# A change to a kernel

A Trainium2 kernel in Tile for eight cores. Each change is traced through the code before it is run; then its result is given, and at the end why.

## The inputs

From the reference program:

~~~python
kernel_name = 'mk_early_fusion_d1_tok_img1024_r4_37cdb2'
~~~

The reference program's inputs, by name, type and shape, before any split over the cores:

~~~text
x: bfloat16 [4, 5, 128, 128]
txt: bfloat16 [4, 512, 256]
L0_tok_W: bfloat16 [320, 256]
L0_tok_gamma: bfloat16 [256]
L0_attn_norm_w: bfloat16 [256]
L0_attn_Wq: bfloat16 [256, 1024]
L0_attn_Wkv: bfloat16 [256, 2048]
L0_attn_Wout: bfloat16 [1024, 256]
L0_attn_Wg: bfloat16 [256, 16]
L0_ffn_gate_w: bfloat16 [256, 8]
L0_ffn_w1: bfloat16 [8, 256, 1024]
L0_ffn_w2: bfloat16 [8, 1024, 256]
~~~

## The kernel

This version passes the check below.

~~~python
from contextlib import ExitStack
import concourse.bass as bass
import concourse.tile as tile
from concourse import mybir
from concourse.libnrt import PhysicalAddress, logical_to_physical_core_id
from concourse.masks import make_identity
from concourse.replica_groups import get_dma_mask_from_physical
BF = mybir.dt.bfloat16
FH = mybir.dt.float16
F32 = mybir.dt.float32
ACTF = mybir.ActivationFunctionType
ALU = mybir.AluOpType
AX = mybir.AxisListType
PSUM = bass.MemoryType.PSUM
ORDERED = {mybir.EngineType.PE, mybir.EngineType.DVE, mybir.EngineType.Activation}
POOL = mybir.EngineType.Pool
SP = mybir.EngineType.SP
P = 128
NT = 6
NCORES = 8
SLOTS = 192
EPS = 1e-5
RMS_EPS = 1.1920928955078125e-07
CHUNKS = ((0, 2), (2, 4), (4, 6))
SHIFT, SAFE_MIN, SAFE_MAX = 18.0, 1e-30, 1e30
SCORE = 100.0
def input_shard_spec():
    b = ("core_a", "core_b")
    return {
        "x": (b, None, None, None),
        "txt": (b, None, None),
        "L0_attn_Wq": (None, "hbm"),
        "L0_attn_Wout": ("hbm", None),
        "L0_attn_Wg": (None, "hbm"),
        "L0_ffn_w1": ("hbm", None, None),
        "L0_ffn_w2": ("hbm", None, None),
    }
def on_act(e, j):
    return j < NT - 1 or e != 2
def in_turn(*steps):
    steps = list(steps)
    while steps:
        for step in list(steps):
            try:
                next(step)
            except StopIteration:
                steps.remove(step)
def rank_of(arm):
    return arm.logical % NCORES
def route(arm, rank):
    logical = arm.logical - arm.logical % NCORES + rank
    phys = logical_to_physical_core_id(logical, arm.node_id_4, trn_type="TRN2")
    pa = PhysicalAddress.from_phys(phys, node_id=arm.node_id_4)
    return pa.pnc, pa.rid, get_dma_mask_from_physical(int(arm) % 128, phys)
def kernel(tc: tile.TileContext, ins: dict, outs: list) -> None:
    with ExitStack() as est:
        Kernel(tc, ins, outs[0], est).run()
class Kernel:
    def __init__(self, tc, ins, out, est):
        self.tc, self.nc, self.ins, self.out, self.est = tc, tc.nc, ins, out, est
        self.cp = est.enter_context(tc.tile_pool(name="const", bufs=1))
        self.wp = est.enter_context(tc.tile_pool(name="work", bufs=3))
        self.groups = [list(range(NCORES))]
    def run(self):
        tc, cp = self.tc, self.cp
        self.recv = cp.tile([P, NT, 256], FH, name="recv")
        self.recv2 = cp.tile([P, NT, 256], FH, name="recv2")
        self.fin = cp.tile([P, 4, NT, 256], BF, name="fin")
        self.flags = cp.tile([P, NCORES, 16], F32, name="flags")
        self.nc.vector.memset(self.recv2[:].rearrange("p j c -> p (j c)").bitcast(F32), 0.0)
        shared = [self.recv[:], self.recv2[:], self.fin[:], self.flags[:]]
        self.true_max = False
        with tc.collective(replica_groups=self.groups, shared_outs=shared, sems=NT + 2 * len(CHUNKS) + 1) as cc:
            self.cc = cc
            self.loads()
            self.consts()
            self.layer()
        unsafe = self.nc.values_load(self.flag[0:1, 0:1], min_val=0, max_val=1)
        with tc.If(unsafe > 0):
            self.again()
    def again(self):
        tc, nc, cp = self.tc, self.nc, self.cp
        self.true_max = True
        self.unlimit = cp.tile([P, 1], F32, name="unlimit")
        nc.vector.reciprocal(out=self.unlimit[:], in_=self.limit[:])
        nc.vector.tensor_scalar(out=self.unlimit[:], in0=self.unlimit[:], scalar1=0.125, scalar2=None, op0=ALU.mult)
        self.headsel = cp.tile([8, 8, P], BF, name="headsel")
        nc.gpsimd.memset(self.headsel[:], 1.0)
        nc.gpsimd.affine_select(
            out=self.headsel[:], in_=self.headsel[:], compare_op=ALU.is_equal, fill=0.0, base=0,
            pattern=[[-1, 8], [0, P]], channel_multiplier=1,
        )
        shared = [self.recv[:], self.recv2[:], self.fin[:]]
        with tc.collective(replica_groups=self.groups, shared_outs=shared, sems=NT + 2 * len(CHUNKS)) as cc:
            self.cc = cc
            self.layer()
    def layer(self):
        tc = self.tc
        with tc.tile_pool(name="ps_a", bufs=4, space=PSUM) as self.sp, tc.tile_pool(
            name="ps_m", bufs=2, space=PSUM
        ) as self.mp, tc.tile_pool(name="ps_g", bufs=2, space=PSUM) as self.gp:
            with tc.tile_pool(name="pt", bufs=22) as self.ptp:
                if not self.true_max:
                    self.alloc()
                with tc.manual_schedule(engines=ORDERED):
                    self.stages()
            with tc.tile_pool(name="ep", bufs=1, reuse_waits="tile") as ep:
                self.moe(ep)
    def stages(self):
        fast = not self.true_max
        groups = [(i, g) for i in range(NT) for g in range(i + 1)]
        slots = [[] for _ in range(len(groups) + 12)]
        for i in range(NT):
            first, last = i * (i + 1) // 2, i * (i + 1) // 2 + i
            for slot, step, args in (
                (first + (i + 2) // 2, self.values, (i, 0)),
                (last + 1, self.values, (i, 1)),
                (last + 3, self.turn_values, (i,)),
                (last + 4, self.project, (i,)),
                (last + 8, self.residual, (i,)),
                (last + 9, self.turn_residual, (i,)),
                (last + 10, self.gate, (i,)),
                (last + 11, self.keys, (i,)),
                (last + 13, self.turn_keys, (i,)),
                (last + 14, self.keep_keys, (i,)),
            ):
                if slot < len(groups) - 2:
                    slots[slot].insert(0 if i == NT - 1 else len(slots[slot]), (step, args))
        self.blk = [{} for _ in range(NT)]
        self.kept = {}
        if fast:
            self.tokens()
        else:
            self.scores(*groups[0])
            self.scores(*groups[1])
        for n in range(len(groups)):
            if n + 2 < len(groups):
                self.scores(*groups[n + 2])
            in_turn(*(step(*args) for step, args in slots[n]))
            if fast and n == 4:
                self.late_consts()
        self.tail()
    def tail(self):
        l = NT - 1
        c = [self.compare(j) for j in range(NT)]
        v, g3, k3, t3 = self.values(l, 1), self.gate(l - 2), self.keys(l - 2), self.turn_keys(l - 2)
        tv, pj = self.turn_values(l, 6), self.project(l)
        r4, tr4, g4 = self.residual(l - 1), self.turn_residual(l - 1, 2), self.gate(l - 1, 4)
        k4, t4 = self.keys(l - 1), self.turn_keys(l - 1, 12)
        r5, tr5, g5, k5, t5 = self.residual(l), self.turn_residual(l), self.gate(l), self.keys(l), self.turn_keys(l, 12)
        n = [self.count(j, 4 if j == l - 1 else 0) for j in range(l)]
        f0, f1 = self.finish(0), self.finish(1)
        x0, x1 = self.gather(0, 6), self.gather(1)
        def go(*steps):
            for step in steps:
                next(step, None)
        hn = [self.normal(j) for j in range(NT)]
        go(c[0], c[0], v, self.keep_keys(l - 3), g3, v, g3, v, g3, v)
        go(c[0], c[0], c[1], c[1])
        go(tv, k3, k3, k3, tv)
        go(c[1], c[1], t3, c[2], pj, self.keep_keys(l - 2), hn[0], c[2], r4, pj)
        go(tr4, r4, tr4, r4, r4, c[2], c[2])
        go(n[0], g4, g4, n[0], n[0], n[0], hn[1])
        go(c[3], g4, n[1], n[1], n[1], n[1], c[3], c[3], c[3], hn[2])
        go(k4, k4, k4, t4, r5, tr5, self.keep_keys(l - 1), r5, tr5, r5, r5, c[4], g5, n[2], g5, n[2], n[2], n[2])
        go(g5, c[4], c[4], hn[3])
        go(k5, k5, k5, t5, c[4], n[3], hn[4], self.keep_keys(l))
        go(c[5], n[3], n[3], n[3], c[5])
        go(hn[5], n[4], n[4], n[4], n[4], f0, f0, f0)
        go(*([f0] * NT), c[5])
        self.last = c[5]
        warm = self.wp.tile([P, 1], F32, name="warm")
        self.nc.scalar.activation(out=warm[:], in_=self.kept["G", l][0][:, 1, 3:4], func=ACTF.Gelu)
        u0 = self.up(0)
        go(x0, f1, x0, f1, f1, f1, f1, f1, x0, *([f1] * NT), u0, u0, c[5], x1, u0, x1, u0, x1)
        in_turn(self.up(1))
        if not self.true_max:
            self.send_check()
    def bank(self, pool, name, spins, dtype=F32):
        ps = pool.tile([P, 512], F32, name=name)
        for _ in range(spins):
            self.nc.tensor.matmul(
                ps[:, 0:256], lhsT=self.ident[:], rhs=self.w16["q"][:, 0, 0:256], start=True, stop=True
            )
        return ps[:].bitcast(dtype)
    def limiter(self):
        nc, cp, wp = self.nc, self.cp, self.wp
        ps = self.mp.tile([P, 2], F32, name="misc")
        nc.tensor.matmul(ps[:], lhsT=self.onesf[:], rhs=self.squares[:], start=True, stop=True)
        tot = wp.tile([P, 2], F32, name="tot")
        nc.vector.tensor_copy(out=tot[:], in_=ps[:])
        prod = wp.tile([P, 1], F32, name="prod")
        nc.vector.tensor_scalar(
            out=prod[:], in0=tot[:, 0:1], scalar1=tot[:, 1:2], scalar2=1e-30, op0=ALU.mult, op1=ALU.add
        )
        nc.gpsimd.tensor_tensor(out=prod[:], in0=prod[:], in1=self.mhalf[:, 0:1], op=ALU.pow)
        self.limit = cp.tile([P, 1], F32, name="limit")
        nc.vector.tensor_scalar(
            out=self.limit[:], in0=prod[:], scalar1=32.0 * SCORE, scalar2=1.0, op0=ALU.mult, op1=ALU.min
        )
    def send_check(self):
        nc, wp, cc = self.nc, self.wp, self.cc
        l = self.lall[:].rearrange("p i h -> p (i h)")
        ok = wp.tile([P, 2, NT * 8], F32, name="ok")
        nc.vector.tensor_scalar(out=ok[:, 0], in0=l, scalar1=1.0 / SAFE_MAX, scalar2=None, op0=ALU.is_ge)
        nc.vector.scalar_tensor_tensor(
            out=ok[:, 1], in0=l, scalar=1.0 / SAFE_MIN, in1=ok[:, 0], op0=ALU.is_le, op1=ALU.mult
        )
        mine = wp.tile([P, 16], F32, name="mine")
        nc.vector.memset(mine[:], 0.0)
        nc.vector.tensor_reduce(out=mine[:, 0:1], in_=ok[:, 1], axis=AX.X, op=ALU.min)
        nc.vector.scalar_tensor_tensor(
            out=mine[:, 0:1], in0=self.limit[:], scalar=1.0, in1=mine[:, 0:1], op0=ALU.is_ge, op1=ALU.mult
        )
        cc.remote_dma_broadcast_einops(
            self.flags[:], mine[:], remote_sem=cc.sems[NT + 2 * len(CHUNKS)], repeat="R p f -> S p R f"
        )
    def read_check(self):
        nc, cp, wp, cc = self.nc, self.cp, self.wp, self.cc
        cc.wait_inc(cc.sems[NT + 2 * len(CHUNKS)], 16, acquire=[self.flags[:]])
        ok = wp.tile([P, 1], BF, name="okall")
        nc.vector.tensor_reduce(out=ok[:], in_=self.flags[:, :, 0], axis=AX.X, op=ALU.min)
        ps = self.gp.tile([1, 1], F32, name="post")
        nc.tensor.matmul(ps[:], lhsT=ok[:], rhs=self.ones[:, 0:1], start=True, stop=True)
        self.flag = cp.tile([1, 1], mybir.dt.int32, name="flag")
        nc.vector.tensor_scalar(out=self.flag[:], in0=ps[:], scalar1=P - 0.5, scalar2=None, op0=ALU.is_lt)
    def minus_max(self, i):
        nc, wp, tok, nb = self.nc, self.wp, slice(i * P, (i + 1) * P), i + 1
        neg = wp.tile([P, 8], BF, name="neg")
        for h in range(8):
            m, r = h // 2, slice(64 * (h % 2), 64 * (h % 2) + 64)
            mx = wp.tile([P, 3], F32, name="rowmax")
            nc.vector.memset(mx[:], -3.0e38)
            for c in range(0, i, 4):
                n = min(4, i - c) * P
                ps = self.sp.tile([P, 512], F32, name="sps")
                nc.tensor.matmul(
                    ps[:, 0:n], lhsT=self.qT[r, m, tok], rhs=self.kT[r, m, c * P : c * P + n], start=True, stop=True
                )
                nc.vector.tensor_reduce(out=mx[:, c // 4 : c // 4 + 1], in_=ps[:, 0:n], axis=AX.X, op=ALU.max)
            ps = self.sp.tile([P, P], F32, name="sps")
            nc.tensor.matmul(ps[:], lhsT=self.qT[r, m, tok], rhs=self.kT[r, m, tok], start=True, stop=True)
            own = wp.tile([P, P], F32, name="diag")
            nc.vector.tensor_copy(out=own[:], in_=ps[:])
            nc.gpsimd.affine_select(
                out=own[:], in_=own[:], compare_op=ALU.is_ge, fill=-3.0e38, base=0, pattern=[[-1, P]],
                channel_multiplier=1,
            )
            nc.vector.tensor_reduce(out=mx[:, 2:3], in_=own[:], axis=AX.X, op=ALU.max)
            nc.vector.tensor_reduce(out=neg[:, h : h + 1], in_=mx[:], axis=AX.X, op=ALU.max, negate=True)
        ps = self.mp.tile([8, P], BF, name="misc")
        nc.tensor.transpose(ps[:], neg[:], self.identb[:])
        rows = wp.tile([8, P], BF, name="negT")
        nc.vector.tensor_copy(out=rows[:], in_=ps[:])
        return rows
    def loads(self):
        nc, ins, cp = self.nc, self.ins, self.cp
        x = ins["x"]
        self.x3 = x3 = cp.tile([40, 2048], BF, name="x3")
        def image(c, eng):
            eng.dma_start(
                out=x3[c * 8 : (c + 1) * 8, :].rearrange("p (i w) -> p i w", i=16),
                in_=x[0, c].rearrange("(i p) w -> p i w", p=8),
            )
        self.txt_sb = cp.tile([P, 4, 256], BF, name="txt_sb")
        nc.gpsimd.dma_start(out=self.txt_sb[:], in_=ins["txt"][0].rearrange("(j p) d -> p j d", p=P))
        self.tokw = cp.tile([40, 8, 256], BF, name="tokw")
        nw = cp.tile([P, 2], BF, name="nw")
        self.gamma = cp.tile([P, 256], BF, name="gamma")
        wq = cp.tile([P, 2, 512], BF, name="wq")
        wk = cp.tile([P, 2, 512], BF, name="wk")
        wv = cp.tile([P, 2, 512], BF, name="wv")
        wg = cp.tile([P, 2, 8], BF, name="wg")
        wkv = ins["L0_attn_Wkv"].rearrange("(k p) d -> p k d", p=P)
        nc.scalar.dma_start(out=self.tokw[:], in_=ins["L0_tok_W"].rearrange("(k q) d -> k q d", q=8))
        for c in range(5):
            image(c, (nc.sync, nc.scalar)[c % 2])
        nc.sync.dma_start(out=nw[:], in_=ins["L0_attn_norm_w"].rearrange("(k p) -> p k", p=P))
        nc.sync.dma_start(out=wq[:], in_=ins["L0_attn_Wq"].rearrange("(k p) d -> p k d", p=P))
        para = nc.scalar.partition_id() % 2
        nc.scalar.dma_start(out=wk[:], in_=wkv[:, :, bass.ds(para * 512, 512)])
        nc.sync.dma_start(
            out=self.gamma[:], in_=ins["L0_tok_gamma"][:].unsqueeze(0).broadcast_to([P, 256])
        )
        nc.scalar.dma_start(out=wv[:], in_=wkv[:, :, bass.ds(para * 512 + 1024, 512)])
        par = nc.sync.partition_id() % 2
        nc.gpsimd.dma_start(out=wg[:], in_=ins["L0_attn_Wg"].rearrange("(k p) d -> p k d", p=P))
        self.warm = cp.tile([P, 1], F32, name="warm0")
        nc.vector.memset(self.warm[:], 0.0)
        self.nw, self.nwf = nw, cp.tile([P, 2], F32, name="nwf")
        self.raw = {"q": wq, "k": wk, "v": wv, "g": wg}
        self.w16 = {n: cp.tile([P, 2, 8 if n == "g" else 512], FH, name="w16" + n) for n in "qkvg"}
        self.squares = cp.tile([P, 2], F32, name="squares")
        self.wo = cp.tile([P, 4, 256], BF, name="wo")
        nc.sync.dma_start(out=self.wo[:], in_=ins["L0_attn_Wout"].rearrange("(k p) d -> p k d", p=P))
        self.gw = cp.tile([P, 2, 8], BF, name="gw")
        gwv = ins["L0_ffn_gate_w"].rearrange("(k p) d -> p k d", p=P)
        nc.sync.dma_start(out=self.gw[:, :, 0:4], in_=gwv[:, :, bass.ds(par * 4, 4)])
        nc.sync.dma_start(out=self.gw[:, :, 4:8], in_=gwv[:, :, bass.ds(4 - par * 4, 4)])
        self.w1 = cp.tile([P, 4, 2, 1024], BF, name="w1")
        self.w2 = cp.tile([P, 4, 8, 256], BF, name="w2")
        for e in range(4):
            nc.sync.dma_start(out=self.w1[:, e], in_=ins["L0_ffn_w1"][e].rearrange("(k p) h -> p k h", p=P))
            nc.sync.dma_start(out=self.w2[:, e], in_=ins["L0_ffn_w2"][e].rearrange("(k p) c -> p k c", p=P))
    def fold(self, name):
        nc = self.nc
        src, dst = self.raw[name], self.w16[name]
        for k in range(2):
            w = self.nwf[:, k : k + 1]
            if name in "qv":
                nc.scalar.activation(out=dst[:, k], in_=src[:, k], func=ACTF.Copy, scale=w)
            else:
                eng = nc.vector if name == "k" else nc.gpsimd
                eng.tensor_scalar(out=dst[:, k], in0=src[:, k], scalar1=w, scalar2=None, op0=ALU.mult)
    def square(self, name):
        sq, n = self.wp.tile([P, 2, 256], FH, name="sq"), "qk".index(name)
        self.nc.scalar.activation(
            out=sq[:], in_=self.w16[name][:, :, ::2], func=ACTF.Square, accum_out=self.squares[:, n : n + 1]
        )
    def consts(self):
        nc, cp = self.nc, self.cp
        self.mhalf = cp.tile([P, 4], F32, name="mhalf")
        nc.gpsimd.memset(self.mhalf[:], -0.5)
        self.onesf = cp.tile([P, P], F32, name="onesf")
        nc.gpsimd.memset(self.onesf[:], 1.0)
        self.ident = cp.tile([P, P], FH, name="ident")
        make_identity(nc, self.ident[:])
        self.vv = cp.tile([P, NT, 8, 65], FH, name="vv")
        nc.gpsimd.memset(self.vv[:, :, :, 64:65], 2.0)
        self.kk = cp.tile([P, NT, 2, 4, 32], FH, name="kk")
        nc.vector.memset(self.kk[:], 1.0)
        nc.gpsimd.memset(self.kk[:, :, 1, :, 2:4], -1.0)
        self.kT2 = cp.tile([P, 2, NT * P], FH, name="kT2")
        tie = cp.tile([P, 2, 4, 32], BF, name="tie")
        nc.gpsimd.memset(tie[:], 2.0**-16)
        pidx = cp.tile([P, 4], F32, name="pidx")
        nc.gpsimd.iota(pidx[:], [[0, 4]], base=0, channel_multiplier=1, allow_small_or_imprecise_dtypes=True)
        for n, sign in ((0, 1.0), (1, -1.0)):
            nc.gpsimd.tensor_scalar(
                out=tie[:, n, :, n], in0=pidx[:], scalar1=sign * 2.0**-16, scalar2=None, op0=ALU.mult
            )
        self.tie = tie
        self.tieT = cp.tile([P, 2, P], BF, name="tieT")
        self.mean256 = cp.tile([P, P], BF, name="mean256")
        nc.gpsimd.memset(self.mean256[:], 1.0 / 256)
        self.identb = cp.tile([P, P], BF, name="identb")
        make_identity(nc, self.identb[:])
        self.iota = cp.tile([P, SLOTS], BF, name="iota")
        nc.gpsimd.iota(
            self.iota[:], [[1, SLOTS]], base=0, channel_multiplier=0, allow_small_or_imprecise_dtypes=True
        )
        self.alpha = cp.tile([P, NT, 4], F32, name="alpha")
        self.beta = cp.tile([P, NT, 4], F32, name="beta")
        nc.gpsimd.memset(self.alpha[:], 0.5)
        for j in range(NT):
            rows = [
                (64.0 * (j + 1) if on_act(e, j) else 0.0) - 1.0
                + sum(64 if on_act(e, k) else 128 for k in range(j + 1, NT))
                for e in range(4)
            ]
            for e in range(4):
                if not on_act(e, j):
                    nc.gpsimd.memset(self.alpha[:, j, e : e + 1], 1.0)
            for v in sorted(set(rows)):
                where = [e for e in range(4) if rows[e] == v]
                step = where[1] - where[0] if len(where) > 1 else 1
                if where == list(range(where[0], where[-1] + 1, step)):
                    nc.gpsimd.memset(self.beta[:, j, where[0] : where[-1] + 1 : step], v)
                else:
                    for e in where:
                        nc.gpsimd.memset(self.beta[:, j, e : e + 1], v)
        self.ones = cp.tile([P, 2], BF, name="ones")
        nc.gpsimd.memset(self.ones[:, 0:1], 1.0)
        nc.gpsimd.memset(self.ones[:, 1:2], 0.5)
    def norm_stats(self, srcs, name, bias, scale):
        nc, wp, n = self.nc, self.wp, len(srcs)
        mv = wp.tile([P, n, 2], F32, name=name + "_mv")
        st = wp.tile([P, n, 6], F32, name=name + "_st")
        for k, src in enumerate(srcs):
            nc.vector.bn_stats(out=st[:, k], in_=src)
        for k in range(n):
            nc.vector.bn_aggr(out=mv[:, k], in_=st[:, k])
        ve = wp.tile([P, n], F32, name=name + "_ve")
        nc.vector.tensor_scalar(out=ve[:], in0=mv[:, :, 1], scalar1=scale, scalar2=bias, op0=ALU.mult, op1=ALU.add)
        rs = wp.tile([P, n], F32, name=name + "_rs")
        nc.gpsimd.tensor_tensor(out=rs[:], in0=ve[:], in1=self.mhalf[:, 0:n], op=ALU.pow)
        return [(mv[:, k, 0:1], rs[:, k : k + 1]) for k in range(n)]
    def mean_var(self, src, name, mv=None):
        nc, wp = self.nc, self.wp
        st = wp.tile([P, 6], F32, name=name + "_st")
        nc.vector.bn_stats(out=st[:], in_=src)
        if mv is None:
            mv = wp.tile([P, 2], F32, name=name + "_mv")[:]
        nc.vector.bn_aggr(out=mv, in_=st[:])
        return mv
    def normalize(self, out, src, mean, rstd):
        self.nc.vector.tensor_scalar(
            out=out, in0=src, scalar1=mean, scalar2=rstd, op0=ALU.subtract, op1=ALU.mult
        )
    def transpose2(self, dst, src, pool, name):
        nc = self.nc
        tp = pool.tile([P, 2, P], FH, name=name)
        for k in range(2):
            nc.tensor.transpose(tp[:, k], src[:, k * P : (k + 1) * P], self.ident[:])
        nc.vector.tensor_copy(out=dst, in_=tp[:])
    def tokens(self):
        nc, cp = self.nc, self.cp
        h0i = cp.tile([P, 2, 256], F32, name="h0i")
        self.h0 = [h0i[:, 0], h0i[:, 1]] + [self.txt_sb[:, j] for j in range(4)]
        x3v = self.x3[:].rearrange("k (n q) -> k n q", q=8)
        hps, T = [], range(2, NT)
        for j in range(2):
            hp = self.sp.tile([P, 256], F32, name="sps")
            for q in range(8):
                nc.tensor.matmul(
                    hp[:], lhsT=x3v[:, j * P : (j + 1) * P, q], rhs=self.tokw[:, q], start=q == 0, stop=q == 7
                )
            hps.append(hp)
        nc.scalar.activation(out=self.warm[:], in_=self.warm[:], func=ACTF.Exp)
        nc.scalar.copy(out=self.nwf[:], in_=self.nw[:])
        stats = self.norm_stats([self.h0[j] for j in T], "ln1", RMS_EPS * EPS, 1.0 + RMS_EPS)
        self.fold("q")
        self.square("q")
        mv0 = self.image_mean(hps[0])
        xn = [self.centred(self.h0[j], *stats[j - 2]) for j in (2, 3)]
        self.fold("k")
        self.square("k")
        self.fold("v")
        self.fold("g")
        st0 = self.image_stats(*mv0)
        self.turn(2, xn[0])
        mv1 = self.image_mean(hps[1])
        self.turn(3, xn[1])
        self.limiter()
        self.qkv(2)
        x0 = self.centred(mv0[1][:], *st0[:2])
        xn += [self.centred(self.h0[j], *stats[j - 2]) for j in (4, 5)]
        self.turn(0, x0)
        st1 = self.image_stats(*mv1)
        self.qkv(3)
        self.turn(4, xn[2])
        self.qkv(0)
        x1 = self.centred(mv1[1][:], *st1[:2])
        self.turn(5, xn[3])
        self.scores(0, 0)
        self.qkv(4)
        self.turn(1, x1)
        self.qkv(5)
        self.qkv(1)
        self.scores(1, 0)
        for j, (mv, st) in enumerate(((mv0, st0), (mv1, st1))):
            nc.gpsimd.tensor_scalar(out=h0i[:, j], in0=mv[1][:], scalar1=st[2], scalar2=None, op0=ALU.mult)
    def late_consts(self):
        nc, cp = self.nc, self.cp
        gps = self.mp.tile([P, 8], F32, name="misc")
        for k in range(2):
            nc.tensor.matmul(gps[:], lhsT=self.mean256[:], rhs=self.gw[:, k], start=k == 0, stop=k == 1)
        self.gwc = cp.tile([P, 2, 8], FH, name="gwc")
        for k in range(2):
            nc.vector.tensor_tensor(out=self.gwc[:, k], in0=self.gw[:, k], in1=gps[:], op=ALU.subtract)
        tp = self.mp.tile([P, 2, P], BF, name="misc")
        for n in range(2):
            nc.tensor.transpose(tp[:, n], self.tie[:, n].rearrange("p e c -> p (e c)"), self.identb[:])
        nc.vector.tensor_copy(out=self.tieT[:], in_=tp[:])
    def image_mean(self, hp):
        nc, wp = self.nc, self.wp
        mv = self.mean_var(hp[:], "tok")
        u = wp.tile([P, 256], F32, name="u")
        nc.vector.scalar_tensor_tensor(
            out=u[:], in0=hp[:], scalar=mv[:, 0:1], in1=self.gamma[:], op0=ALU.subtract, op1=ALU.mult
        )
        ve = wp.tile([P, 2], F32, name="tok_ve")
        nc.vector.tensor_scalar(out=ve[:, 0:1], in0=mv[:, 1:2], scalar1=EPS, scalar2=None, op0=ALU.add)
        t = wp.tile([P, 1], F32, name="tok_t")
        nc.vector.tensor_scalar(
            out=t[:], in0=mv[:, 1:2], scalar1=RMS_EPS * EPS, scalar2=RMS_EPS * EPS * EPS, op0=ALU.mult, op1=ALU.add
        )
        return t, u, ve
    def image_stats(self, t, u, ve):
        nc, wp = self.nc, self.wp
        mu = self.mean_var(u[:], "tokg")
        nc.vector.scalar_tensor_tensor(
            out=ve[:, 1:2], in0=mu[:, 1:2], scalar=1.0 + RMS_EPS, in1=t[:], op0=ALU.mult, op1=ALU.add
        )
        rs = wp.tile([P, 2], F32, name="tok_rs")
        nc.gpsimd.tensor_tensor(out=rs[:], in0=ve[:], in1=self.mhalf[:, 0:2], op=ALU.pow)
        return mu[:, 0:1], rs[:, 1:2], rs[:, 0:1]
    def centred(self, src, mean, rs):
        xn = self.wp.tile([P, 256], FH, name="xn", bufs=4)
        self.normalize(xn[:], src, mean, rs)
        return xn
    def turn(self, j, xn):
        self.transpose2(self.xT[:, :, j * P : (j + 1) * P], xn, self.mp, "misc")
    def alloc(self):
        cp = self.cp
        self.xT = cp.tile([P, 2, NT * P], FH, name="xT")
        self.qT = cp.tile([P, 4, NT * P], FH, name="qT")
        self.kT = cp.tile([P, 4, NT * P], FH, name="kT")
        self.gtanh = cp.tile([P, NT, 8], F32, name="gtanh")
        self.lall = cp.tile([P, NT, 8], F32, name="lall")
        self.own = cp.tile([P, NT, 256], FH, name="own")
        self.hn = cp.tile([P, NT, 256], FH, name="hn")
        self.h1 = cp.tile([P, NT, 256], FH, name="h1")
        self.oh = cp.tile([P, NT, 4, SLOTS], FH, name="oh")
        self.xin = cp.tile([P, 4, 2, SLOTS], FH, name="xin")
        self.hTe = cp.tile([P, 4, 8, SLOTS], FH, name="hTe")
        self.rank = cp.tile([P, 4, NT], F32, name="rank")
    def qkv(self, i):
        nc, tok = self.nc, slice(i * P, (i + 1) * P)
        for name, dst in (("q", self.qT), ("k", self.kT)):
            ps = self.sp.tile([P, 4, P], F32, name="sps")
            w = self.w16[name]
            for m in range(4):
                for k in range(2):
                    nc.tensor.matmul(
                        ps[:, m], lhsT=w[:, k, m * P : (m + 1) * P], rhs=self.xT[:, k, tok], start=k == 0, stop=k == 1
                    )
            if name == "q":
                nc.scalar.mul(out=dst[:, :, tok], in_=ps[:], mul=self.limit[:])
            else:
                nc.vector.tensor_copy(out=dst[:, :, tok], in_=ps[:])
        ps = self.sp.tile([P, 512], F32, name="sps")
        for k in range(2):
            nc.tensor.matmul(ps[:], lhsT=self.xT[:, k, tok], rhs=self.w16["v"][:, k], start=k == 0, stop=k == 1)
        copy = nc.vector.tensor_copy if i < 2 else nc.scalar.copy
        copy(out=self.vv[:, i, :, 0:64], in_=ps[:].rearrange("p (h d) -> p h d", h=8))
        gp = self.mp.tile([P, 8], F32, name="misc")
        for k in range(2):
            nc.tensor.matmul(gp[:], lhsT=self.xT[:, k, tok], rhs=self.w16["g"][:, k], start=k == 0, stop=k == 1)
        nc.scalar.activation(out=self.gtanh[:, i], in_=gp[:], func=ACTF.Tanh, scale=0.5)
    def scores(self, i, g):
        nc, nb = self.nc, i + 1
        if g == 0:
            self.rows = self.minus_max(i) if self.true_max else None
        rows = self.rows
        shift, scale = (0.0, self.unlimit[:]) if self.true_max else (-SHIFT, 0.125)
        sps = [self.sp.tile([P, 4, P], F32, name="sps") for _ in range(2)]
        diag = []
        for s in range(4):
            m, j = divmod(4 * g + s, nb)
            if j == i:
                diag.append(s)
            for hh in range(2):
                r = slice(64 * hh, 64 * hh + 64)
                nc.tensor.matmul(
                    sps[hh][:, s], lhsT=self.kT[r, m, j * P : (j + 1) * P], rhs=self.qT[r, m, i * P : (i + 1) * P],
                    start=True, stop=rows is None,
                )
                if rows is not None:
                    nc.tensor.matmul(
                        sps[hh][:, s], lhsT=self.headsel[:, 2 * m + hh], rhs=rows[:], start=False, stop=True
                    )
        for hh in range(2):
            pt = self.ptp.tile([P, 4, P], BF, name="pt")
            nc.scalar.activation(out=pt[:], in_=sps[hh][:], func=ACTF.Exp, scale=scale, bias=shift)
            if diag:
                step = diag[1] - diag[0] if len(diag) > 1 else 1
                v = pt[:, diag[0] : diag[-1] + 1 : step]
                nc.gpsimd.affine_select(
                    out=v, in_=v, compare_op=ALU.is_ge, fill=0.0, base=0,
                    pattern=[[0, len(diag)], [1, P]], channel_multiplier=-1,
                )
            for s in range(4):
                m, j = divmod(4 * g + s, nb)
                self.blk[i][2 * m + hh, j] = pt[:, s]
    def values(self, i, half):
        nc, wp, blk, b0 = self.nc, self.wp, self.blk[i], 4 * half
        if half == 0:
            self.kept["osb", i] = wp.tile([P, 8, 64], FH, name="osb")
        osb = self.kept["osb", i]
        last = i == NT - 1 and half
        ops = (self.sp if last else self.mp).tile([P, 4, 65], F32, name="sps" if last else "misc")
        for hh in range(4):
            for j in range(i + 1):
                nc.tensor.matmul(
                    ops[:, hh], lhsT=blk[b0 + hh, j], rhs=self.vv[:, j, b0 + hh], start=j == 0, stop=j == i
                )
        yield
        rl = self.lall[:, i, b0 : b0 + 4]
        nc.vector.reciprocal(out=rl, in_=ops[:, :, 64])
        yield
        sc = wp.tile([P, 4], F32, name="sc")
        nc.vector.scalar_tensor_tensor(
            out=sc[:], in0=self.gtanh[:, i, b0 : b0 + 4], scalar=1.0, in1=rl, op0=ALU.add, op1=ALU.mult
        )
        yield
        nc.vector.tensor_tensor(
            out=osb[:, b0 : b0 + 4], in0=ops[:, :, 0:64], in1=sc[:].unsqueeze(2).broadcast_to([P, 4, 64]),
            op=ALU.mult,
        )
    def turn_values(self, i, spins=0):
        nc = self.nc
        tps = self.bank(self.mp, "misc", spins, FH)[:, 0:512].rearrange("p (k q) -> p k q", k=4)
        of = self.kept.pop(("osb", i))[:].rearrange("p h d -> p (h d)")
        for k in range(4):
            nc.tensor.transpose(tps[:, k], of[:, k * P : (k + 1) * P], self.ident[:])
        yield
        oT = self.kept["oT", i] = self.wp.tile([P, 4, P], FH, name="oT")
        nc.vector.tensor_copy(out=oT[:], in_=tps)
    def project(self, i):
        nc, cc, oT = self.nc, self.cc, self.kept.pop(("oT", i))
        wps = self.mp.tile([P, 256], F32, name="misc")
        for k in range(4):
            nc.tensor.matmul(wps[:], lhsT=oT[:, k], rhs=self.wo[:, k], start=k == 0, stop=k == 3)
        yield
        nc.vector.scalar_tensor_tensor(
            out=self.own[:, i], in0=self.h0[i], scalar=0.5, in1=wps[:], op0=ALU.mult, op1=ALU.add
        )
        for arm in self.tc.SwitchCoreId([POOL]):
            pid, rid, mask = route(arm, rank_of(arm) ^ 1)
            cc.remote_dma(
                self.recv[:, i], self.own[:, i], remote_sem=cc.sems[i], pid=pid, routing_id=rid, dma_engine_mask=mask
            )
    def residual(self, i):
        nc, wp, cc = self.nc, self.wp, self.cc
        cc.wait_inc(cc.sems[i], 16, acquire=[self.recv[:, i]])
        h1 = self.h1[:, i]
        nc.vector.tensor_tensor(out=h1, in0=self.own[:, i], in1=self.recv[:, i], op=ALU.add)
        yield
        st = wp.tile([P, 6], F32, name="ln2_st")
        nc.vector.bn_stats(out=st[:], in_=h1)
        yield
        mv = wp.tile([P, 2], F32, name="ln2_mv", bufs=NT)
        nc.vector.bn_aggr(out=mv[:], in_=st[:])
        yield
        ve = wp.tile([P, 1], F32, name="ln2_ve")
        nc.vector.tensor_scalar(out=ve[:], in0=mv[:, 1:2], scalar1=EPS, scalar2=None, op0=ALU.add)
        rs = wp.tile([P, 1], F32, name="ln2_rs", bufs=NT)
        nc.gpsimd.tensor_tensor(out=rs[:], in0=ve[:], in1=self.mhalf[:, 0:1], op=ALU.pow)
        self.kept["ln2", i] = rs[:]
        self.kept["norm", i] = mv[:, 0:1], rs[:]
    def turn_residual(self, i, spins=0):
        nc = self.nc
        tp = self.bank(self.gp, "post", spins, FH)[:, 0:256].rearrange("p (k q) -> p k q", k=2)
        for k in range(2):
            nc.tensor.transpose(tp[:, k], self.h1[:, i, k * P : (k + 1) * P], self.ident[:])
        yield
        hT = self.kept["hT", i] = self.wp.tile([P, 2, P], FH, name="hT")
        nc.vector.tensor_copy(out=hT[:], in_=tp)
    def gate(self, i, spins=0):
        nc, wp = self.nc, self.wp
        hT = self.kept.pop(("hT", i))
        gp = self.bank(self.gp, "post", spins)[:, 0:8]
        for k in range(2):
            nc.tensor.matmul(gp, lhsT=hT[:, k], rhs=self.gwc[:, k], start=k == 0, stop=k == 1)
        yield
        mx = wp.tile([P, 1], F32, name="mx")
        nc.vector.tensor_reduce(out=mx[:], in_=gp, axis=AX.X, op=ALU.max, negate=True)
        yield
        rs = self.kept.pop(("ln2", i))
        nb = wp.tile([P, 1], F32, name="nb")
        nc.vector.tensor_tensor(out=nb[:], in0=mx[:], in1=rs, op=ALU.mult)
        ex = wp.tile([P, 8], F32, name="ex")
        se = wp.tile([P, 1], F32, name="se")
        nc.scalar.activation(out=ex[:], in_=gp, func=ACTF.Exp, scale=rs, bias=nb[:], accum_out=se[:])
        self.kept["ex", i] = ex, se
    def keys(self, i):
        nc, wp = self.nc, self.wp
        ex, se = self.kept.pop(("ex", i))
        rse = wp.tile([P, 1], F32, name="rse")
        nc.vector.reciprocal(out=rse[:], in_=se[:])
        yield
        flat = self.kk[:, i].rearrange("p n e c -> p (n e c)")
        hi, lo = (flat[:, c : c + 252].rearrange("p (n r) -> p n r", n=2)[:, :, 0:97:32] for c in (2, 3))
        full = wp.tile([P, 4], F32, name="full")
        for dst, src in ((hi, ex[:, 0:4].unsqueeze(1).broadcast_to([P, 2, 4])), (full[:], ex[:, 0:4])):
            nc.vector.tensor_scalar(
                out=dst, in0=src, scalar1=rse[:], scalar2=2.0**14, op0=ALU.mult, op1=ALU.mult
            )
        yield
        nc.vector.tensor_tensor(
            out=lo, in0=full[:].unsqueeze(1).broadcast_to([P, 2, 4]), in1=hi, op=ALU.subtract
        )
    def turn_keys(self, i, spins=0):
        nc = self.nc
        tp = self.bank(self.gp, "post", spins, FH)[:, 0:256].rearrange("p (k q) -> p k q", k=2)
        self.kept["keys", i] = tp
        for n in range(2):
            nc.tensor.transpose(tp[:, n], self.kk[:, i, n].rearrange("p e c -> p (e c)"), self.ident[:])
        yield
    def keep_keys(self, i):
        self.nc.vector.tensor_copy(
            out=self.kT2[:, :, i * P : (i + 1) * P], in_=self.kept.pop(("keys", i))
        )
        yield
    def normal(self, i):
        self.normalize(self.hn[:, i], self.h1[:, i], *self.kept.pop(("norm", i)))
        yield
    def gather(self, e, spins=0):
        nc = self.nc
        ps = self.bank(self.gp, "post", spins)[:, 0 : 2 * SLOTS].rearrange("p (k s) -> p k s", k=2)
        for cb in range(2):
            for j in range(NT):
                nc.tensor.matmul(
                    ps[:, cb], lhsT=self.hn[:, j, cb * P : (cb + 1) * P], rhs=self.oh[:, j, e],
                    start=j == 0, stop=j == NT - 1,
                )
            yield
        nc.vector.tensor_copy(out=self.xin[:, e], in_=ps)
    def compare(self, j):
        nc, wp, n = self.nc, self.wp, (j + 1) * P
        pieces = [(c0, min(n, c0 + 512)) for c0 in range(0, n, 512)]
        racc = wp.tile([P, len(pieces), 4], F32, name=f"racc{len(pieces)}")
        G = [wp.tile([P, NT * P], BF, name="G", bufs=8) for _ in range(4)]
        self.kept["G", j] = racc, G
        for e in (0, 1, 3, 2) if j == NT - 1 else range(4):
            for x, (c0, c1) in enumerate(pieces):
                rows, trow = slice(32 * e, 32 * e + 4), slice(32 * e, 32 * e + 2)
                w, last = c1 - c0, c1 == n
                dps = self.sp.tile([P, 512], F32, name="sps")
                nc.tensor.matmul(
                    dps[:, 0:w], lhsT=self.kT2[rows, 0, j * P : (j + 1) * P], rhs=self.kT2[rows, 1, c0:c1],
                    start=True, stop=not last, tile_position=(32 * e, 0),
                )
                if last:
                    nc.tensor.matmul(
                        dps[:, w - P : w], lhsT=self.tieT[trow, 0], rhs=self.tieT[trow, 1], start=False, stop=True,
                        tile_position=(32 * e, 0),
                    )
                acc = racc[:, x, e : e + 1]
                if on_act(e, j):
                    nc.scalar.activation(
                        out=G[e][:, c0:c1], in_=dps[:, 0:w], func=ACTF.Sign, bias=2.0**-60, accum_out=acc
                    )
                else:
                    nc.vector.tensor_scalar(
                        out=G[e][:, c0:c1], in0=dps[:, 0:w], scalar1=0.0, scalar2=0.0, op0=ALU.is_ge, op1=ALU.add,
                        accum_out=acc,
                    )
            yield
    def count(self, j, spins=0):
        nc, wp = self.nc, self.wp
        racc, G = self.kept.pop(("G", j))
        if j:
            cs = self.bank(self.mp, "misc", spins)[:, 0 : 4 * NT].rearrange("p (e i) -> p e i", e=4)
            for e in range(4):
                k = 1 if on_act(e, j) else 0
                for i in range(j):
                    nc.tensor.matmul(
                        cs[:, e, i : i + 1], lhsT=G[e][:, i * P : (i + 1) * P], rhs=self.ones[:, k : k + 1],
                        start=True, stop=True,
                    )
        yield
        row = racc[:, 0]
        if racc.shape[1] == 2:
            nc.vector.tensor_tensor(out=row, in0=row, in1=racc[:, 1], op=ALU.add)
        t2 = wp.tile([P, 4], F32, name="t2")
        nc.vector.tensor_tensor(out=t2[:], in0=row, in1=self.alpha[:, j], op=ALU.mult)
        yield
        nc.vector.tensor_tensor(out=self.rank[:, :, j], in0=t2[:], in1=self.beta[:, j], op=ALU.add)
        yield
        if j:
            r = self.rank[:, :, 0:j]
            nc.vector.tensor_tensor(out=r, in0=r, in1=cs[:, :, 0:j], op=ALU.subtract)
    def finish(self, e):
        nc, j = self.nc, NT - 1
        racc, G = self.kept["G", j]
        act = on_act(e, j)
        cs = self.mp.tile([P, NT], F32, name="misc")
        for i in range(j):
            nc.tensor.matmul(
                cs[:, i : i + 1], lhsT=G[e][:, i * P : (i + 1) * P], rhs=self.ones[:, act : act + 1],
                start=True, stop=True,
            )
        row, rank = racc[:, 0, e : e + 1], self.rank[:, e]
        yield
        nc.vector.tensor_tensor(out=row, in0=row, in1=racc[:, 1, e : e + 1], op=ALU.add)
        yield
        nc.vector.tensor_tensor(out=rank[:, 0:j], in0=rank[:, 0:j], in1=cs[:, 0:j], op=ALU.subtract)
        nc.vector.tensor_scalar(
            out=rank[:, j:NT], in0=row, scalar1=0.5 if act else 1.0, scalar2=(64.0 * NT if act else 0.0) - 1.0,
            op0=ALU.mult, op1=ALU.add,
        )
        yield
        for j in range(NT):
            nc.vector.tensor_scalar(
                out=self.oh[:, j, e], in0=self.iota[:], scalar1=rank[:, j : j + 1], scalar2=None, op0=ALU.is_equal
            )
            yield
    def up(self, e):
        nc = self.nc
        for m in range(0, 8, 2):
            ps = self.sp.tile([P, 2, SLOTS], F32, name="sps")
            for mm in range(2):
                for k in range(2):
                    nc.tensor.matmul(
                        ps[:, mm], lhsT=self.w1[:, e, k, (m + mm) * P : (m + mm + 1) * P], rhs=self.xin[:, e, k],
                        start=k == 0, stop=k == 1,
                    )
            nc.scalar.activation(out=self.hTe[:, e, m : m + 2], in_=ps[:], func=ACTF.Gelu)
            yield
    def moe(self, ep):
        nc, tc, rank = self.nc, self.tc, self.rank
        oh = self.oh
        hT = self.hTe
        ohT = ep.tile([P, 6, NT * P], FH, name="ohT")
        y = ep.tile([P, 6, 256], FH, name="y")
        psl = ep.tile([P, 6], F32, name="psl")
        facc = ep.tile([P, NT, 256], F32, name="facc")
        part = ep.tile([P, NT, 256], FH, name="part")
        res = ep.tile([P, NT, 256], BF, name="res")
        for q in range(2):
            pair = a, b = (2 * q, 2 * q + 1)
            parts = [[(a, 0, 0, P)], [(a, P, 0, 64), (b, 0, 64, 64)], [(b, 64, 0, P)]]
            for e in pair:
                if q == 0:
                    in_turn(self.finish(2 + e))
                else:
                    in_turn(self.gather(e))
            if q:
                for e in pair:
                    in_turn(self.up(e))
            for c, segs in enumerate(parts):
                c += 3 * q
                tp = self.sp.tile([P, NT * P], FH, name="sps")
                src = oh[:].rearrange("p j e s -> p j (e s)")[:, :, c * P : (c + 1) * P]
                for j in range(NT):
                    nc.tensor.transpose(tp[:, j * P : (j + 1) * P], src[:, j], self.ident[:])
                nc.vector.tensor_copy(out=ohT[:, c], in_=tp[:])
                pps = self.gp.tile([P, 1], F32, name="post")
                for e, s0, p0, n in segs:
                    for j in range(NT):
                        nc.tensor.matmul(
                            pps[p0 : p0 + n], lhsT=oh[:, j, e, s0 : s0 + n], rhs=self.kk[:, j, 1, e, 0:1],
                            start=j == 0, stop=j == NT - 1,
                        )
                nc.vector.tensor_scalar(
                    out=psl[:, c : c + 1], in0=pps[:], scalar1=2.0**-14, scalar2=None, op0=ALU.mult
                )
            for c, segs in enumerate(parts):
                c += 3 * q
                ps = self.mp.tile([P, 256], F32, name="misc")
                for k in range(8):
                    for e, s0, p0, n in segs:
                        nc.tensor.matmul(
                            ps[p0 : p0 + n], lhsT=hT[:, e, k, s0 : s0 + n], rhs=self.w2[:, e, k],
                            start=k == 0, stop=k == 7,
                        )
                nc.vector.tensor_scalar(
                    out=y[:, c], in0=ps[:], scalar1=psl[:, c : c + 1], scalar2=None, op0=ALU.mult
                )
            for j in range(NT):
                ps = self.sp.tile([P, 256], F32, name="sps")
                for c in range(3 * q, 3 * q + 3):
                    nc.tensor.matmul(
                        ps[:], lhsT=ohT[:, c, j * P : (j + 1) * P], rhs=y[:, c], start=c == 3 * q,
                        stop=c == 3 * q + 2,
                    )
                if q == 0:
                    nc.vector.scalar_tensor_tensor(
                        out=facc[:, j], in0=self.h1[:, j], scalar=0.5, in1=ps[:], op0=ALU.mult, op1=ALU.add
                    )
                else:
                    nc.vector.tensor_tensor(out=part[:, j], in0=facc[:, j], in1=ps[:], op=ALU.add)
                if not (q or j or self.true_max):
                    self.read_check()
                if q and j + 1 in [c1 for _, c1 in CHUNKS]:
                    self.swap_halves(part, j // 2)
        for c in range(len(CHUNKS)):
            self.to_rank0(part, res, c)
    def swap_halves(self, part, c):
        cc, js = self.cc, slice(*CHUNKS[c])
        for arm in self.tc.SwitchCoreId([POOL]):
            r = rank_of(arm)
            pid, rid, mask = route(arm, r ^ 1)
            theirs = slice(64, 128) if r % 2 == 0 else slice(0, 64)
            cc.remote_dma(
                self.recv2[theirs, js], part[theirs, js], remote_sem=cc.sems[NT + c], pid=pid, routing_id=rid,
                dma_engine_mask=mask,
            )
    def to_rank0(self, part, res, c):
        nc, cc, fin, js = self.nc, self.cc, self.fin, slice(*CHUNKS[c])
        cc.wait_inc(cc.sems[NT + c], 16, acquire=[self.recv2[:, js]])
        nc.vector.tensor_tensor(out=res[:, js], in0=part[:, js], in1=self.recv2[:, js], op=ALU.add)
        sem = cc.sems[NT + len(CHUNKS) + c]
        outv = self.out.rearrange("b (j p) d -> p b j d", p=P)
        for arm in self.tc.SwitchCoreId([POOL, SP]):
            r = rank_of(arm)
            if r != 0:
                pid, rid, mask = route(arm, 0)
                mine = slice(64, 128) if r % 2 else slice(0, 64)
                cc.remote_dma(
                    fin[mine, r // 2, js], res[mine, js], remote_sem=sem, pid=pid, routing_id=rid, dma_engine_mask=mask
                )
            else:
                nc.sync.dma_start(out=outv[0:64, 0, js], in_=res[0:64, js])
                cc.wait_inc(sem, 3 * 16 + 4 * 8, acquire=[fin[:, :, js]])
                nc.sync.dma_start(out=outv[64:128, 0, js], in_=fin[64:128, 0, js])
                for j in range(*CHUNKS[c]):
                    nc.sync.dma_start(out=outv[:, 1:4, j], in_=fin[:, 1:4, j])
~~~

## The check

Each version is built for the chip and then run in the instruction-level simulator with its race detector on. The run must end, and the outputs must be finite and agree with the reference within bounds. A version can fail by a data race, a semaphore race, a deadlock, NaN or inf, wrong values, a read of memory that it has not written, or a refusal by the build. The simulator fills memory that was never written with NaN and refuses most reads of bytes that still belong to an earlier tile. Tile gives a tile its slot at its first write; tiles of one tag take their slots in the order in which the code first writes them, while other ready work may be reordered; a deadlock over slots is found when the kernel is built. The race detector takes semaphore waits and drains, with what follows from them, as order. Queue order serves between TensorE's matmuls and transposes, except in the row-tile case below; on another engine it does not order a compute instruction's write after an earlier compute instruction's read, whatever the distance. It also counts as data races, when nothing orders them, two engines on one PSUM bank and 32-partition quadrant, reads included; two matmuls from different row tiles of one tiling mode into one bank and quadrant; and two Pool instructions in which different Q7 cores both read or both write the same 16 partitions, the cores being counted from each operand's start partition. A wait on an engine's compute instruction covers its earlier compute instructions. Most reads of SBUF or PSUM bytes last written under another tensor's name are refused, padding included.

## Change 1, to the kernel above

~~~diff
--- before.py
+++ after.py
@@ -124,7 +124,7 @@
                 (last + 13, self.turn_keys, (i,)),
                 (last + 14, self.keep_keys, (i,)),
             ):
-                if slot < len(groups) - 2:
+                if slot < len(groups) - 1:
                     slots[slot].insert(0 if i == NT - 1 else len(slots[slot]), (step, args))
         self.blk = [{} for _ in range(NT)]
         self.kept = {}
@@ -143,11 +143,12 @@
     def tail(self):
         l = NT - 1
         c = [self.compare(j) for j in range(NT)]
-        v, g3, k3, t3 = self.values(l, 1), self.gate(l - 2), self.keys(l - 2), self.turn_keys(l - 2)
-        tv, pj = self.turn_values(l, 6), self.project(l)
-        r4, tr4, g4 = self.residual(l - 1), self.turn_residual(l - 1, 2), self.gate(l - 1, 4)
-        k4, t4 = self.keys(l - 1), self.turn_keys(l - 1, 12)
-        r5, tr5, g5, k5, t5 = self.residual(l), self.turn_residual(l), self.gate(l), self.keys(l), self.turn_keys(l, 12)
+        v, k3, t3 = self.values(l, 1), self.keys(l - 2), self.turn_keys(l - 2)
+        tv, pj = self.turn_values(l, 4), self.project(l)
+        r4, tr4, g4 = self.residual(l - 1), self.turn_residual(l - 1, 3), self.gate(l - 1, 3)
+        k4, t4 = self.keys(l - 1), self.turn_keys(l - 1, 9)
+        r5, tr5, g5 = self.residual(l), self.turn_residual(l, 2), self.gate(l, 3)
+        k5, t5 = self.keys(l), self.turn_keys(l, 8)
         n = [self.count(j, 4 if j == l - 1 else 0) for j in range(l)]
         f0, f1 = self.finish(0), self.finish(1)
         x0, x1 = self.gather(0, 6), self.gather(1)
@@ -155,18 +156,12 @@
             for step in steps:
                 next(step, None)
         hn = [self.normal(j) for j in range(NT)]
-        go(c[0], c[0], v, self.keep_keys(l - 3), g3, v, g3, v, g3, v)
-        go(c[0], c[0], c[1], c[1])
-        go(tv, k3, k3, k3, tv)
-        go(c[1], c[1], t3, c[2], pj, self.keep_keys(l - 2), hn[0], c[2], r4, pj)
-        go(tr4, r4, tr4, r4, r4, c[2], c[2])
-        go(n[0], g4, g4, n[0], n[0], n[0], hn[1])
-        go(c[3], g4, n[1], n[1], n[1], n[1], c[3], c[3], c[3], hn[2])
-        go(k4, k4, k4, t4, r5, tr5, self.keep_keys(l - 1), r5, tr5, r5, r5, c[4], g5, n[2], g5, n[2], n[2], n[2])
-        go(g5, c[4], c[4], hn[3])
-        go(k5, k5, k5, t5, c[4], n[3], hn[4], self.keep_keys(l))
-        go(c[5], n[3], n[3], n[3], c[5])
-        go(hn[5], n[4], n[4], n[4], n[4], f0, f0, f0)
+        go(c[0], c[0], k3, k3, k3, v, t3, c[0], c[0], c[1], c[1], v, v, v, self.keep_keys(l - 2), c[1], c[1], tv, tv)
+        go(c[2], c[2], pj, n[0], n[0], n[0], pj, c[2], c[2], tr4, r4, hn[0], r4, tr4, r4, n[0], r4)
+        go(c[3], g4, g4, c[3], n[1], g4, n[1], n[1], c[3], n[1], hn[1], n[2], c[3], k4, k4, k4, t4, n[2], n[2], n[2])
+        go(r5, tr5, self.keep_keys(l - 1), r5, tr5, n[3], c[4], r5, r5, g5, n[3], g5, n[3], hn[2], g5, c[4], n[3], hn[3])
+        go(c[4], c[4], k5, k5, k5, t5, hn[4], self.keep_keys(l))
+        go(c[5], n[4], c[5], hn[5], n[4], n[4], n[4], f0, f0, f0)
         go(*([f0] * NT), c[5])
         self.last = c[5]
         warm = self.wp.tile([P, 1], F32, name="warm")
@@ -569,7 +564,7 @@
             self.kept["osb", i] = wp.tile([P, 8, 64], FH, name="osb")
         osb = self.kept["osb", i]
         last = i == NT - 1 and half
-        ops = (self.sp if last else self.mp).tile([P, 4, 65], F32, name="sps" if last else "misc")
+        ops = (self.gp if last else self.mp).tile([P, 4, 65], F32, name="post" if last else "misc")
         for hh in range(4):
             for j in range(i + 1):
                 nc.tensor.matmul(
~~~

### Trace

1. Hunks, in the diff's order.
 - `stages`: the bound on `slot` goes from `len(groups) - 2` = 19 to 20, so steps with slot 19 enter `slots`.
 - `tail`, definitions: `g3` is dropped. The spin counts of `tv`, `tr4`, `g4`, `t4`, `tr5`, `g5` and `t5` change. These touch tags "misc" and "post".
 - `tail`, `go` lines: the first twelve become six in a new interleaving. This touches `kT2`, `h1`, `hn`, `rank`, and tags "G", "racc1", "racc2", "sps", "misc", "post".
 - `values`: the last half takes its PSUM tile from `gp`/"post" instead of `sp`/"sps".

2. The bound. With 21 groups, `last` is 0, 2, 5, 9, 14, 20 for i = 0..5. Slot 19 is met by `keep_keys(2)` (5+14) and `gate(3)` (9+10). For i = 4 the slots are 13, 15, 17, 18, 22 and later; for i = 5 they are 18, 21 and later. So exactly the two steps removed from the tail (`self.keep_keys(l - 3)` and `g3`) move into `slots[19]`. `gate(3)` pops `hT` 3, stored by `turn_residual(3)` at slot 18, and `ln2` 3, stored by `residual(3)` at slot 17. `keep_keys(2)` pops keys left by `turn_keys(2)` at slot 18. Neither step is lost or doubled.

3. "post" around slot 19. At n = 18, `turn_keys(2)` and `turn_residual(3)` hold the two slots. At n = 19, `in_turn` runs `keep_keys(2)` first, and the `hT` copy was already issued, so the tile of `gate(3)` finds a slot. This closes.

4. `values(5, 1)` on "post". Its tile [P, 4, 65] F32 is 1040 bytes, inside one 2 KiB bank. In line 1, `v` takes one slot and `t3` the other. The next "post" tile is that of `tr4`, and before it come `v, v, v` (last reads of `ops`) and `self.keep_keys(l - 2)`. Do three tiles need to be live? The gate tile's readers, `tensor_reduce` and the Exp, stand in slot 19, before `v`. At most two are live, so no cycle arises.

5. Line 1, remaining steps. `k3` has `ex` 3 from slot 19, and `t3` follows all three `k3` steps. `c[0]` and `c[1]` read `kT2` columns up to 256, kept at slots 14 and 16. `tv` pops `osb` 5 after the fourth `v`. With 4 spins the bank still fits `[:, 0:512]` of FH in 1024 bytes. These close.

6. Line 2: `go(c[2], c[2], pj, n[0], n[0], n[0], pj, c[2], c[2], tr4, r4, hn[0], r4, tr4, r4, n[0], r4)`. `c[2]` needs columns 0:384, and `keep_keys(2)` ran at slot 19. The "G" tag has 8 slots: `c[0]` and `c[1]` fill them, and `count(0)` has no matmul on G because of `if j:`, so the four tiles of `c[0]` free after their own writes. `pj` pops `oT` after the second `tv`. The matching old lines ran `..., c[2], r4, pj)` and then `go(tr4, r4, tr4, ...)`.

7. Is `h1[:, 4]` written before `tr4` reads it? The first `next` of `tr4` runs `turn_residual(4, 3)` up to its yield: three spin matmuls, then `nc.tensor.transpose(tp[:, k], self.h1[:, i, k * P : (k + 1) * P], self.ident[:])` with i = 4. The only writer of those bytes is `residual(4)`: `nc.vector.tensor_tensor(out=h1, in0=self.own[:, i], in1=self.recv[:, i], op=ALU.add)`, in the first step of `r4`. Could that step have run earlier? The slot of `residual(4)` is 14+8 = 22, above the new bound of 20. Line 1 holds no `r4`. All four `r4` occurrences are in line 2, the first directly after `tr4`. Nothing else in the code fills `h1`: `alloc` makes it with `cp.tile`, without a memset, and `residual(0..3)` wrote only slices 0..3.

8. Can tracing repair the order? Creating the generators in the order `r4, tr4` runs no body code; only `next` does. Dependencies follow the order in which instructions are traced, so the transposes get no wait on the later add; instead, the add waits for the transposes as a write after a read. PE and DVE are in `ORDERED` under `manual_schedule`, and no edge puts the add first. The read is therefore ordered ahead of the write on every schedule. It is not a race but a read of 256 FH elements per partition never written, which the simulator holds as NaN.

9. What follows from it. The second `tr4` copies the transposed bytes to `hT` 4, and `g4` multiplies them by `gwc`. Exp, `ex`, `rse`, `kk` and the ranks of block 4 would all carry NaN. In `again()`, `h1` would hold first-pass values, but the first pass comes before it.

10. Would the build stop first on slots? Line 3 has two `c[3]` steps before the first `n[1]`. Their Sign writes need "G" slots of `c[1]`, released by the PE matmuls of `n[1]`. On PE before `n[1]` stand only `c[3]` matmuls into "sps", which has four slots freed by the earlier Signs of `c[2]`, and `g4`, whose `hT` comes from DVE. None waits for the Signs of `c[3]`, so PE reaches `n[1]` and ACT goes on. For "racc1" with 3 slots, `c[3]` needs that of `c[0]`, read in the second `n[0]` in line 2. No cycle.

11. Remaining lines. `n[2]` precedes `c[4]`, and `n[3]` precedes `c[5]`, for "G". `t4` holds one "post" slot until `keep_keys(l - 1)` while `tr5` takes the other; `keep_keys(l - 1)` comes before the second `tr5` and does not depend on it. `r5` comes before `tr5` in line 4, unlike the pair for block 4. `c[4]` follows `keep_keys(4)`, and `c[5]` follows `keep_keys(5)`. Step counts match: four for each `n`, three for `g4` and `g5`, four for `c[4]`. `f0` follows `c[5]` for e = 0 and 1. No second fault is seen.

12. Weighing. The slot bound, "post" use and tag counts close. The certain fault is the `tr4` before `r4` in line 2: the transposes of block 4 read `h1[:, 4]` before any write. It holds on every schedule and core. The forecast is a failure by reading never-written memory, with NaN spreading into the gate as the nearest alternative form.

Verdict before the run: it reads memory that it has not written, or goes out of bounds (chance of passing: 2 in 100).

### Result

The version produced NaN or inf.

~~~text
concourse.bass_interp.WorkerFailure: Worker process crashed during simulation: 3 (exit code 1), 4 (exit code 1)
Worker 3 raised bass_rust.NonfiniteError: post_4481 has 32768 nan elements, 100%
(The other workers' errors are in this exception's `raised`, and on stderr.)
~~~

## Trying a fix

Steps 7 to 9 found it: `tr4` precedes `r4` in the second `go` line. The 32768 NaN in `post_4481` equal 128 partitions times the 256 elements `turn_residual(4)` transposes. The block-4 add must be traced first; `tr5` already follows `r5`.

~~~diff
--- before.py
+++ after.py
@@ -158,5 +158,5 @@
         hn = [self.normal(j) for j in range(NT)]
         go(c[0], c[0], k3, k3, k3, v, t3, c[0], c[0], c[1], c[1], v, v, v, self.keep_keys(l - 2), c[1], c[1], tv, tv)
-        go(c[2], c[2], pj, n[0], n[0], n[0], pj, c[2], c[2], tr4, r4, hn[0], r4, tr4, r4, n[0], r4)
+        go(c[2], c[2], pj, n[0], n[0], n[0], pj, c[2], c[2], r4, tr4, hn[0], r4, tr4, r4, n[0], r4)
         go(c[3], g4, g4, c[3], n[1], g4, n[1], n[1], c[3], n[1], hn[1], n[2], c[3], k4, k4, k4, t4, n[2], n[2], n[2])
         go(r5, tr5, self.keep_keys(l - 1), r5, tr5, n[3], c[4], r5, r5, g5, n[3], g5, n[3], hn[2], g5, c[4], n[3], hn[3])
~~~

The add of `residual(4)` is now traced before the transposes, so they wait for it and read finite `h1[:, 4]`. Step counts stay at four for `r4` and two for `tr4`. PE now waits there for DVE and the peer's send from slot 18, which needs nothing later. The remaining risk is a fault in the new interleaving that the NaN hid; the counts of "G", "racc1" and "post" close on paper. Chance of passing: 90 in 100.

The patched version passed the check.

The run confirms that tracing the block-4 add ahead of its transposes removes the NaN, and that the "G", "racc1" and "post" slots close in the new interleaving; the patched version was not run on a chip. The swap cures the fault and keeps every hunk of the change. The three spins of `tr4` do not read `h1` and still stand before its transposes. By the code, the end of the first `go` line would also be a place for the first `r4`; that version was not run.

## Why change 1 failed

Generators run in the order in which `go` calls them, and Tile takes dependencies from the order in which instructions are traced, so a read traced before its only writer gets no wait on it. Before the change, the first `r4` stood in the line before `go(tr4, ...)`, followed there only by `pj`.

On a chip the transposes would also read leftover SBUF bytes, and `gate(4)` would compute block 4's routing from them. The code itself therefore shows harm; no chip run was made.

The trace in hindsight. The forecast was right about the cause: steps 7 and 8 are the deciding steps, and they hold. Step 12 missed only the form of the failure: it put the read itself first and NaN as "the nearest alternative form"; the message shows that the run let the read through and stopped on NaN in a "post" tile.

The slot, "G" and "racc1" doubts of steps 4, 6, 10 and 11 are settled by the patched version, which passes with everything but that one swap unchanged. No step rested on left-out lines.

To carry over. When a hand-written interleaving of generator steps is rearranged, check for each pair that the step writing a value is called before the step that is to read that value, because Tile builds dependencies from trace order.
